# A change to a kernel

A Trainium2 kernel in raw Bass. Each change is traced through the code before it is run; then its result is given, and at the end why.

## The inputs

From the reference program:

~~~python
kernel_name = 'mk_lm_tower_d1_tok_ids768_r4_295233'
~~~

The reference program's inputs, by name, type and shape:

~~~text
x: int32 [32, 256]
mask_BS_i1_0: int32 [32, 256]
L0_tok_emb_word: float32 [8000, 192]
L0_tok_emb_pos: float32 [1024, 192]
L0_tok_emb_ln_s: float32 [192]
L0_tok_emb_ln_b: float32 [192]
L0_tok_Wq: float32 [4, 192, 192]
L0_tok_bq: float32 [4, 192]
L0_tok_Wk: float32 [4, 192, 192]
L0_tok_bk: float32 [4, 192]
L0_tok_Wv: float32 [4, 192, 192]
L0_tok_bv: float32 [4, 192]
L0_tok_Wo: float32 [4, 192, 192]
L0_tok_bo: float32 [4, 192]
L0_tok_ln1_s: float32 [4, 192]
L0_tok_ln1_b: float32 [4, 192]
L0_tok_W1: float32 [4, 192, 768]
L0_tok_b1: float32 [4, 768]
L0_tok_W2: float32 [4, 768, 192]
L0_tok_b2: float32 [4, 192]
L0_tok_ln2_s: float32 [4, 192]
L0_tok_ln2_b: float32 [4, 192]
L0_attn_W_attn: float32 [192, 576]
L0_attn_b_attn: float32 [576]
L0_attn_W_proj: float32 [192, 192]
L0_attn_b_proj: float32 [192]
L0_ffn_gate_weight: float32 [16, 192]
L0_ffn_Wg: float32 [16, 768, 192]
L0_ffn_Wu: float32 [16, 768, 192]
L0_ffn_Wd: float32 [16, 192, 768]
L0_ffn_Ws_g: float32 [384, 192]
L0_ffn_Ws_u: float32 [384, 192]
L0_ffn_Ws_d: float32 [192, 384]
~~~

## The kernel

This version passes the check below. Parts that the changes do not touch are left out, as marked.

~~~python
import numpy as np
import concourse.bass as bass
from concourse import mybir
from collections import namedtuple
from contextlib import ExitStack
F32 = mybir.dt.float32
BF16 = mybir.dt.bfloat16
I32 = mybir.dt.int32
ALU = mybir.AluOpType
ACT = mybir.ActivationFunctionType
AX = mybir.AxisListType.X
P = 128
D = 192
# ... lines 14 to 16 left out
S = 256
W = 64
T = S // P
FF = 768
FC = FF // P
FS = 384
FSC = FS // P
E = 16
NST = 2
# ... lines 26 to 29 left out
XROW = SIG0 + E
NEG_BAND = -1.0e30
NEG_KEY = -1.0e30
M_FLOOR = -4.0e9
SCALE = 0.25
ST = (0, 1)
BAND_COLS = [(0, 0, 192), (192, 64, 192)]
CAUSAL_Q = [(0, 0, 128), (128, 0, 256)]
CAUSAL_K = [(0, 0, 256), (256, 128, 128)]
SCOLS = 384
# ... lines 40 to 42 left out
TOK_BACK_LINKS = 6
MASK_LINKS = 1
# ... lines 45 to 50 stand in the diff
Turn = namedtuple("Turn", "s it pair wqk wv wb wf")
PROD = (6, 10, 13)
LEAD = 2
def constants():
    def cols(ranges, fn):
        m = np.zeros((P, SCOLS), np.float32)
        for t, (c, f0, w) in enumerate(ranges):
# ... lines 58 to 68 left out
    far = cols(BAND_COLS, lambda a, b: np.where((np.abs(a // W - b // W) <= 1) & (np.abs(a - b) > W), -NEG_BAND, 0.0))
# ... lines 70 to 84 left out
    before = same & (r[:, None] < r[None, :])
# ... lines 86 to 96 left out
def wait_apart(eng, sem, value, held, held_value):
    eng.lower_val(value)
    eng.wait_ge(held, held_value)
    eng.wait_ge(sem, value)
class Semaphores:
    def __init__(self, nc):
        self.nc, self.all = nc, []
    def __call__(self, name):
        self.all.append(self.nc.alloc_semaphore(name))
        return self.all[-1]
    def lift(self, sems):
        for s in sems:
            self.nc.sync.sem_inc(s, 1)
        self.nc.all_engine_barrier()
    def close(self):
        self.nc.clear_and_free_semaphores(self.all)
        self.nc.all_engine_barrier()
        self.all = []
class Phase:
    def __init__(self, sems, counts, tag, lifted):
        self.n, self.lifted = counts, lifted
        self.sem = {k: [sems(f"{tag}_{k}{s}") for s in ST] for k in counts}
        sems.lift([x for k in lifted for x in self.sem[k]])
    def value(self, key, it, k=None):
        n = self.n[key]
        return it * n + ((n if k is None else k) + (key in self.lifted))
    def wait(self, eng, key, s, it, k=None):
        assert k != 0 or key in self.lifted, key
        eng.wait_ge(self.sem[key][s], self.value(key, it, k))
    def wait_apart(self, eng, key, s, it, k, held, held_value):
        wait_apart(eng, self.sem[key][s], self.value(key, it, k), held, held_value)
    def inc(self, ins, key, s):
        ins.then_inc(self.sem[key][s], 16 if key in ("h_in", "am_in", "h_st", "x_st", "y_st", "s_st", "xp", "mr", "mT", "r_in") else 1)
def build(nc, a, out, B, L, V):
    ctx = ExitStack()
    with ctx:
        N = B * S
        NT = N // P
        PAIRS = B // NST
        NIT = L * PAIRS
        CAP = N // E * 2
        hbuf = nc.dram_tensor("hbuf", [(L + 1) * N + NST * S, D], F32, kind="Internal").ap()
        xs = nc.dram_tensor("xs", [N, XROW], F32, kind="Internal").ap()
# ... lines 140 to 274 stand in the diff
    NIT = L * PAIRS
    with ExitStack() as ctx:
        sb = lambda name, shape, dt: ctx.enter_context(nc.sbuf_tensor(name, shape, dt))
        sbs = lambda name, shape, dt: [sb(f"{name}{s}", shape, dt) for s in ST]
        sem = Semaphores(nc)
        banks = [ctx.enter_context(nc.psum_tensor(f"banks{s}", [P, 4, 512], F32)) for s in ST]
# ... lines 281 to 291 left out
        eye = sb("eye", [P, P], F32)
        eyeb = sb("eyeb", [P, P], BF16)
        maskf = sb("maskf", [P, 4, SCOLS], F32)
        maskb = sb("maskb", [P, 4, SCOLS], BF16)
        far = sb("far", [P, SCOLS + T], F32)
        rope = sb("rope", [P, T, 3, DH], F32)
        kb_i = sb("kb_i", [P, NT], I32)
        kb = sb("kb", [P, NT + T], F32)
        amc = sb("amc", [P, NT], F32)
        live = sb("live", [P, NT + T], F32)
        amp = sb("amp", [P, NT], F32)
        half = sb("half", [P, T], F32)
        hcur = sbs("hcur", [P, T, D], F32)
# ... lines 305 to 328 left out
        hout = sbs("hout", [P, T, D], F32)
        stt = sbs("stt", [P, T, 6], F32)
        mv = sbs("mv", [P, T, 2], F32)
        ve = sbs("ve", [P, T], F32)
# ... lines 333 to 338 stand in the diff
        sig = sbs("sig", [P, T, E], F32)
# ... lines 340 to 345 stand in the diff
            aT_ps=1, aT=1, wo_ps=1, var1=1, rstd1=1, h1=1, h1T_ps=1, h1T=1)
        ctx.callback(sem.close)
        layer_sems = Semaphores(nc)
        tok = Phase(layer_sems, dict(
# ... lines 350 to 355 stand in the diff
            for c in range(2):
                for t in range(T):
                    last = nc.tensor.transpose(dst[0:DC, c * S + t * P:c * S + (t + 1) * P],
                                               src[:, t, c * DC:(c + 1) * DC], eye[:])
            return last
        def pe_hidden_T(ph, pe, G, F, causal):
# ... lines 362 to 364 left out
            ph.wait(pe, "x0" if causal else "h_in", s, G.it)
# ... lines 366 to 429 left out
        def pe_products(ph, pe, K, g, kcols):
# ... lines 431 to 437 left out
            at = (g % 2) * S
# ... lines 439 to 478 left out
        def up_cols(ph, f):
            at = f * P if ph is tok else (f % 2) * FS + (f // 2) * P
# ... lines 481 to 701 left out
        class Chain:
            def __init__(self, ph, dve, turn, key):
                self.ph, self.dve, self.key, self.s, self.k = ph, dve, key, turn.s, 0
                self.base = turn.it * ph.n[key]
            def link(self, fn):
                if self.k:
                    self.wait()
                self.inc(fn())
            def inc(self, ins):
                self.k += 1
                ins.then_inc(self.ph.sem[self.key][self.s], 1)
            def wait(self):
                self.dve.wait_ge(self.ph.sem[self.key][self.s], self.base + self.k)
            def wait_apart(self, held, held_value):
                wait_apart(self.dve, self.ph.sem[self.key][self.s], self.base + self.k, held, held_value)
            def end(self):
                assert self.k == self.ph.n[self.key], (self.key, self.k)
# ... lines 719 to 798 left out
        def dve_row_max(ph, dve, F, p, qcols):
            s = F.s
            ph.wait(dve, "sc1", s, F.it, 2 * p + 2)
            src, at = banks[s][:, 2 * (p % 2):2 * (p % 2) + 2, :], slice(2 * p, 2 * p + 2)
# ... lines 803 to 838 left out
        def input_norm_begin(ph, dve, turn):
            ch = Chain(ph, dve, turn, "nl")
            ph.wait(dve, "h_in", turn.s, turn.it)
            norm_stats(ch, hcur[turn.s])
            norm_mean(ch)
            norm_var(ch, "var0", 1e-5)
# ... lines 845 to 851 stand in the diff
                dve_sums(ph, dve, bc, K, amp[:, bass.ds(K.pair * (NST * T) + s * T, T)])
                dve_divide(ph, dve, bc, K, True)
            if F:
# ... lines 855 to 860 stand in the diff
                bc.inc(nc.vector.tensor_tensor(flat_tok(h1[s]), bank[s][1][:, 0:2 * D], flat_tok(resid[s]), ALU.add))
                bc.wait()
# ... lines 863 to 868 left out
                bc.end()
            if G:
                ph.wait(dve, "qk", G.s, G.it)
                second = Chain(ph, dve, G, "sl")
# ... lines 873 to 878 stand in the diff
                ph.wait(dve, "w2_ps", b, B.it)
                ph.wait(dve, "hb2", b, B.it)
                ph.wait(dve, "h_st", b, B.it, 0)
                ph.inc(nc.vector.tensor_tensor(flat_tok(hout[b]), bank[1 - b][0][:, 0:2 * D], flat_tok(resid2[b]), ALU.add),
# ... lines 883 to 967 left out
        def pool_rstd(ph, pool, turn, var, done):
            s = turn.s
            ph.wait(pool, var, s, turn.it)
            ph.inc(nc.gpsimd.tensor_tensor(rstd[s][:], ve[s][:], half[:], ALU.pow), done, s)
        def pool_masks(ph, pool, F):
            s = F.s
            mc = Chain(ph, pool, F, "ml")
            ph.wait(pool, "am_in", s, F.it)
            ph.wait(pool, "h1", s, F.it, 0)
            mc.inc(nc.gpsimd.tensor_tensor(amb[s][:], far[:, 0:SCOLS], amb[s][:], ALU.mult))
# ... lines 978 to 986 stand in the diff
                pool.wait_ge(w_back, K.wb)
# ... lines 988 to 993 stand in the diff
            if F:
                input_rstd(ph, pool, F.s, F.it + 1)
            if K:
                pool_rstd(ph, pool, K, "var1", "rstd1")
        def sp_maxima(ph, sp, F, held, held_value):
# ... lines 999 to 1002 left out
            ph.wait_apart(sp, "mr", s, F.it, None, held, held_value)
            sp.wait_ge(held, held_value)
# ... lines 1005 to 1025 stand in the diff
                    turn(0, it, n, l))
            half_of(tok, eng, new(1, it + 2, 0), new(0, it + 2, 0), turn(1, it + 1, n + 1, l), turn(0, it + 1, n + 1, l),
                    turn(1, it, n, l))
            half_of(tok, eng, new(0, it + 3, 1), new(1, it + 2, 0), new(0, it + 2, 0), turn(1, it + 1, n + 1, l),
# ... lines 1030 to 1032 left out
        def causal_layer(eng, half_of, ph):
# ... lines 1034 to 1038 left out
            with eng.Fori(0, PAIRS - 2) as i:
                half_of(ph, eng, seq(0, i + 2), seq(1, i + 1), seq(0, i + 1), seq(1, i), seq(0, i))
                half_of(ph, eng, seq(1, i + 2), seq(0, i + 2), seq(1, i + 1), seq(0, i + 1), seq(1, i))
            n = PAIRS - 1
            half_of(ph, eng, None, seq(1, n), seq(0, n), seq(1, n - 1), seq(0, n - 1))
# ... lines 1044 to 1066 stand in the diff
                nc.vector.memset(stack[s][:, :, 1, :, DC + 1:DC + 3], -1.0).then_inc(c_ok, 1)
            nc.vector.memset(ve[0][:], 1.0).then_inc(c_ok, 1)
            nc.vector.memset(ve[1][:], 1.0).then_inc(c_ok, 1)
            for s in ST:
                nc.vector.memset(hTa[s][DC:DC + 1], 1.0)
# ... lines 1072 to 1097 stand in the diff
                    tok.wait_apart(sp, "h1", s, F.it, 0, c_in, 112)
                    rows = hbuf[bass.ds(F.it * (NST * S) + s * S, S), :]
                    tok.inc(sp.dma_start(resid[s][:], rows.rearrange("(t p) d -> p t d", p=P)), "r_in", s)
                def transposes(V, K):
# ... lines 1102 to 1104 left out
                    tok.wait_apart(sp, "stk", s, V.it, None, c_in, 112)
                    if K:
                        tok.wait(sp, "sc2", K.s, K.it)
                    sp.wait_ge(c_in, 112)
# ... lines 1109 to 1111 left out
                def load_masks(F):
                    tok.wait_apart(sp, "ms", F.s, F.it, None, c_in, 112)
                    load_am(F.pair + 1, F.s)
                def store(B):
                    s = B.s
                    tok.wait_apart(sp, "h2", s, B.it, None, c_in, 112)
                    rows = hbuf[bass.ds((B.it + PAIRS) * (NST * S) + s * S, S), :]
                    tok.inc(sp.dma_start(rows.rearrange("(t p) d -> p t d", p=P), hout[s][:]), "h_st", s)
                def load_qk(l):
                    sp.dma_start(wqk[:], a["wqkv"][bass.ds(l, 1), :, :, 0:2 * D].rearrange("o p c n -> (o p) c n")).then_inc(w_qk, 16)
                def load_v(l):
                    sp.dma_start(wv[:], a["wqkv"][bass.ds(l, 1), :, :, 2 * D:3 * D].rearrange("o p c n -> (o p) c n")).then_inc(w_v, 16)
                def load_back(l):
                    sp.dma_start(wo[:], a["wo"][bass.ds(l, 1)].rearrange("o p c n -> (o p) c n")).then_inc(w_back, 16)
                    sp.dma_start(vec[:], a["vec"][bass.ds(l, 1), 4 * D:7 * D].to_broadcast([P, 3 * D])).then_inc(w_back, 16)
                def load_ffn(l):
                    for dst, key in ((w1, "w1"), (w2, "w2")):
# ... lines 1129 to 1155 stand in the diff
                        tok.wait_apart(sp, "qk", 1, it + 1, None, c_in, 112)
                        load_qk(l + 1)
                    def next_v():
                        tok.wait_apart(sp, "v", 1, it + 1, None, c_in, 112)
                        load_v(l + 1)
# ... lines 1161 to 1168 stand in the diff
                    half(new(1, it + 2, 0), new(0, it + 2, 0), turn(1, it + 1, -1, l), turn(0, it + 1, n + 1, l),
                         turn(1, it, n, l))
                    half(new(0, it + 3, 1), new(1, it + 2, 0), new(0, it + 2, 0), turn(1, it + 1, n + 1, l),
                         turn(0, it + 1, n + 1, l), next_back)
                    half(new(1, it + 3, 1), new(0, it + 3, 1), new(1, it + 2, 0), new(0, it + 2, 0),
# ... lines 1174 to 1190 stand in the diff
                sp.wait_ge(w_v, 16 * (L + 1))
# ... lines 1192 to 1197 stand in the diff
                    sp.wait_ge(tok.sem["am_in"][s], 16 * (NIT + 1))
                    sp.wait_ge(tok.sem["xp"][s], 32 * NIT + 1)
                    sp.wait_ge(tok.sem["mr"][s], 16 * NIT)
                    sp.wait_ge(tok.sem["mT"][s], 16 * NIT)
# ... lines 1202 to 1217 stand in the diff
                token_layers(pe, tensor_token)
        layer_sems.close()
        car = Phase(sem, dict(
# ... lines 1221 to 1225 left out
        with nc.Block() as block:
            @block.sync
            def _(sp):
                sp.dma_start(gw[:], a["gw"]).then_inc(c_in, 16)
                def load_h(i, s):
                    rows = hbuf[bass.ds(i * (NST * S) + (L * N + s * S), S), :]
                    car.inc(sp.dma_start(hcur[s][:], rows.rearrange("(t p) d -> p t d", p=P)), "h_in", s)
                def sync_half(ph, sp, G, V, F, K, B):
                    if F:
# ... lines 1235 to 1237 left out
                        ph.wait_apart(sp, "h1", s, F.it, 0, c_in, 16 * 8)
                        rows = hbuf[bass.ds(F.it * (NST * S) + (L * N + s * S), S), :]
                        ph.inc(sp.dma_start(resid[s][:], rows.rearrange("(t p) d -> p t d", p=P)), "r_in", s)
                    if V:
# ... lines 1242 to 1244 left out
                        ph.wait_apart(sp, "stk", s, V.it, None, c_in, 16 * 8)
                        if K:
                            ph.wait(sp, "sc2", K.s, K.it)
                        sp.wait_ge(c_in, 16 * 8)
# ... lines 1249 to 1253 left out
                    if B:
                        s = B.s
                        rows = bass.ds(B.it * (NST * S) + s * S, S)
                        ph.wait(sp, "sig", s, B.it)
                        ph.inc(sp.dma_start(xs[rows, :].rearrange("(t p) d -> p t d", p=P), xr[s][:]), "x_st", s)
                        ph.wait_apart(sp, "sT", s, B.it, None, c_in, 16 * 8)
# ... lines 1260 to 1265 left out
                for s in ST:
                    for key, n in (("h_in", PAIRS + 1), ("x_st", PAIRS), ("s_st", PAIRS), ("y_st", PAIRS), ("xp", 2 * PAIRS),
                                   ("mr", PAIRS), ("mT", PAIRS), ("r_in", PAIRS)):
                        sp.wait_ge(car.sem[key][s], 16 * n + (key in car.lifted))
            @block.gpsimd
            def _(pool):
                for s in ST:
                    input_rstd(car, pool, s, 0)
                causal_layer(pool, pool_causal, car)
            @block.scalar
            def _(act):
                act.wait_ge(c_in, 16 * 8)
                causal_layer(act, scalar_causal, car)
            @block.vector
            def _(dve):
                dve.wait_ge(c_in, 16 * 8)
                for s in ST:
                    input_norm_begin(car, dve, Turn(s, 0, 0, None, None, None, None))
                    input_norm_end(car, dve, Turn(s, 0, 0, None, None, None, None))
                causal_layer(dve, vector_causal, car)
            @block.tensor
            def _(pe):
                pe.wait_ge(c_in, 16 * 8)
                causal_layer(pe, tensor_causal, car)
def route(nc, a, xs, sd, ids_d, out, N, CAP):
# ... lines 1291 to 1294 left out
    G = CAP // P
# ... lines 1296 to 1299 left out
    with ExitStack() as ctx:
        sem = Semaphores(nc)
# ... lines 1302 to 1304 left out
        before = sel("before", [P, P], F32)
# ... lines 1306 to 1331 left out
        sb = lambda name, shape, dt: ctx.enter_context(nc.sbuf_tensor("exp_" + name, shape, dt))
        eye = sb("eye_x", [P, P], F32)
# ... lines 1334 to 1360 left out
        chain, blk_in, blk_out, hl_ok, tr_ok, hlT_ok = (sem("s_chain"), sem("s_bin"), sem("s_bout"),
# ... lines 1362 to 1366 left out
        block = ctx.enter_context(nc.Block())
        @block.sync
        def _(sp):
# ... lines 1370 to 1399 left out
        def _(pool):
            def gather(i, u):
                wait_apart(pool, i_in[u], i * 16 + 16, eye_in, 16)
                for g in range(G):
                    pool.indirect_dma_start(xg[u][:, g, :], None, xs,
                                            bass.IndirectOffsetOnAxis(ap=idx[u][:, g:g + 1], axis=0)
                                            ).then_inc(g_in[u], 16)
            def scatter(i, u):
                if not (isinstance(i, int) and i * 2 + u == 0):
                    pool.wait_ge(y_st, (i * 2 + u) * (16 * G))
                for g in range(G):
                    if g % 2 == 0:
                        wait_apart(pool, y_ok, (i * 2 + u) * NX + (g // 2 + 2), eye_in, 16)
                    pool.indirect_dma_start(y_out, bass.IndirectOffsetOnAxis(ap=idx[u][:, g:g + 1], axis=0),
                                            yb[u][:, g, :], None, compute_op=ALU.add).then_inc(y_st, 16)
            pool.wait_ge(eye_in, 16)
            gather(0, 0)
            gather(0, 1)
            for u in U:
                scatter(0, u)
                gather(1, u)
            with pool.Fori(1, E // 2 - 1) as i:
                for u in U:
                    scatter(i, u)
                    gather(i + 1, u)
            for u in U:
                scatter(E // 2 - 1, u)
        @block.scalar
        def _(act):
            def read_xT(e):
                for k in range(1, NX, 2):
                    act.wait_ge(xT_ps, e * NX + k + 1)
                    nc.scalar.copy(xT[:, :, k * 2 * P:(k + 1) * 2 * P], ps_x[k % 2][:].rearrange("p (c n) -> p c n", c=2)
                                   ).then_inc(xT_s, 1)
            def gates(e):
                for k in range(NF):
                    act.wait_ge(g_ps, e * NF + k + 1)
                    act.wait_ge(hid_ok, e * NF + max(k, 1))
                    nc.scalar.activation(sg[k % 2][:], ps_g[k % 2][:], ACT.Silu).then_inc(sg_ok, 1)
            read_xT(0)
            with act.Fori(0, E // 2 - 1) as i:
                for u in U:
                    gates(i * 2 + u)
                    read_xT(i * 2 + (u + 1))
            gates(E - 2)
            read_xT(E - 1)
            gates(E - 1)
        @block.vector
        def _(dve):
# ... lines 1449 to 1468 left out
            def link(ins):
                n[0] += 1
                ins.then_inc(chain, 1)
                dve.wait_ge(chain, n[0])
# ... lines 1473 to 1583 left out
        def _(pe):
# ... lines 1585 to 1622 left out
            def gate_up(i, u):
# ... lines 1624 to 1627 left out
                def piece(n, c, top, start, stop):
# ... lines 1629 to 1635 left out
                    rows = slice(0, D64) if top else slice(D64, P)
# ... lines 1637 to 1654 left out
            def ids(j, u):
# ... lines 1656 to 1701 left out
def kernel(**inputs):
# ... lines 1703 to 1705 left out
    tok = {k[len("L0_tok_"):]: v for k, v in g.items() if k.startswith("L0_tok_")}
    B = g["x"].shape[0]
    L = tok["Wq"].shape[0]
    V = tok["emb_word"].shape[0]
# ... lines 1710 to 1744 left out
~~~

## The check

Each version is built for the chip and then run in the instruction-level simulator with its race detector on. The run must end, and the outputs must be finite and agree with the reference within bounds. A version can fail by a data race, a semaphore race, a deadlock, NaN or inf, wrong values, a read of memory that it has not written, or a refusal by the build. The simulator fills memory that was never written with NaN and refuses most reads of bytes that still belong to an earlier tile. The race detector takes semaphore waits and drains, with what follows from them, as order. Queue order serves between TensorE's matmuls and transposes, except in the row-tile case below; on another engine it does not order a compute instruction's write after an earlier compute instruction's read, whatever the distance. It also counts as data races, when nothing orders them, two engines on one PSUM bank and 32-partition quadrant, reads included; two matmuls from different row tiles of one tiling mode into one bank and quadrant; and two Pool instructions in which different Q7 cores both read or both write the same 16 partitions, the cores being counted from each operand's start partition. A wait on an engine's compute instruction covers its earlier compute instructions. Most reads of SBUF or PSUM bytes last written under another tensor's name are refused, padding included.

## Change 1, to the kernel above

~~~diff
--- before.py
+++ after.py
@@ -45,6 +45,9 @@
 FFN_LINKS = 3
 CAUSAL_BACK_LINKS = 5
 SCORE_LINKS = 1
+EMBED_LINKS = 4
+FIRST_LINKS = 15
+EMBED_AHEAD = 2
 NPAIR = 3
 UP_BEGIN = (0, 1, 2)
 UP_REST = (3, 4, 5)
@@ -140,135 +143,9 @@
         sd = nc.dram_tensor("sd", [E, N], F32, kind="Internal").ap()
         am_d = nc.dram_tensor("am_d", [B + NST, SCOLS], F32, kind="Internal").ap()
         ids_d = nc.dram_tensor("ids_d", [E, CAP], I32, kind="Internal").ap()
-        embed(nc, a, hbuf, am_d, B, V, (L + 1) * N)
-        tower(nc, a, hbuf, am_d, xs, sd, out, B, L)
+        tower(nc, a, hbuf, am_d, xs, sd, out, B, L, V)
         route(nc, a, xs, sd, ids_d, out, N, CAP)
-def embed(nc, a, hbuf, am_d, B, V, HROWS):
-    N = B * S
-    NT = N // P
-    G = 4
-    STEPS = NT // G
-    PAST = 2
-    MASK_LINKS = 15
-    with ExitStack() as ctx:
-        sb = lambda name, shape, dt: ctx.enter_context(nc.sbuf_tensor("emb_" + name, shape, dt))
-        sem = Semaphores(nc)
-        ids_raw = sb("ids_raw", [P, NT], I32)
-        idf = sb("idf", [P, NT], F32)
-        neg = sb("neg", [P, NT], F32)
-        ids = sb("ids", [P, NT], I32)
-        emb = sb("emb", [P, NT, D], F32)
-        pos = sb("pos", [P, T, D], F32)
-        lnw = sb("lnw", [P, 2 * D], F32)
-        st = [sb(f"st{u}", [P, G, 6], F32) for u in range(2)]
-        mv = [sb(f"mv{u}", [P, G, 2], F32) for u in range(2)]
-        ve = [sb(f"ve{u}", [P, G], F32) for u in range(2)]
-        half = sb("half", [P, G], F32)
-        rstd = [sb(f"rstd{u}", [P, G], F32) for u in range(2)]
-        z = [sb(f"z{u}", [P, G, D], F32) for u in range(2)]
-        mi = sb("mi", [B, S], I32)
-        PADW = S + 2 * W
-        mw = [sb("mw0", [B, PADW], F32), sb("mw1", [B, PADW], F32)]
-        in_sem, row_sem, mask_sem, am_st = sem("e_in"), sem("e_row"), sem("e_mask"), sem("e_amst")
-        ids_ok, gathered = sem("e_ids"), [sem(f"e_gath{g}") for g in range(STEPS)]
-        chain, var_ok, rstd_ok, z_ok, z_out, const_ok = (sem("e_chain"), sem("e_var"), sem("e_rstd"), sem("e_z"),
-                                                         [sem(f"e_zout{u}") for u in range(2)], sem("e_const"))
-        ctx.callback(sem.close)
-        block = ctx.enter_context(nc.Block())
-        @block.sync
-        def _(sp):
-            sp.dma_start(ids_raw[:], a["x"].rearrange("b (t p) -> p (b t)", p=P), allow_slow_non_contiguous=True).then_inc(in_sem, 16)
-            sp.dma_start(pos[:], a["emb_pos"].rearrange("(t p) d -> p t d", p=P)).then_inc(row_sem, 16)
-            sp.dma_start(lnw[:], a["emb_ln"].to_broadcast([P, 2 * D])).then_inc(row_sem, 16)
-            sp.dma_start(mi[:], a["mask"]).then_inc(mask_sem, 16)
-            sp.wait_ge(chain, MASK_LINKS)
-            for c, f0, w in BAND_COLS:
-                sp.dma_start(am_d[0:B, c:c + w], mw[0][:, f0:f0 + w]).then_inc(am_st, 16)
-                sp.dma_start(am_d[B:B + NST, c:c + w], mw[0][0:NST, f0:f0 + w]).then_inc(am_st, 16)
-            for g in range(STEPS):
-                sp.wait_ge(z_ok, g + 1)
-                rows = hbuf[g * G * P:(g + 1) * G * P, :]
-                sp.dma_start(rows.rearrange("(t p) d -> p t d", p=P), z[g % 2][:]).then_inc(z_out[g % 2], 16)
-                if g == 0:
-                    rows = hbuf[HROWS:HROWS + G * P, :]
-                    sp.dma_start(rows.rearrange("(t p) d -> p t d", p=P), z[0][:]).then_inc(z_out[0], 16)
-            for u in range(2):
-                sp.wait_ge(z_out[u], 16 * (STEPS // 2 + (u == 0)))
-            sp.wait_ge(am_st, 64)
-        @block.gpsimd
-        def _(pool):
-            nc.gpsimd.memset(half[:], -0.5).then_inc(const_ok, 1)
-            pool.wait_ge(ids_ok, 1)
-            for g in range(STEPS + PAST):
-                if g < STEPS:
-                    for t in range(g * G, (g + 1) * G):
-                        pool.indirect_dma_start(emb[:, t, :], None, a["emb_word"],
-                                                bass.IndirectOffsetOnAxis(ap=ids[:, t:t + 1], axis=0)
-                                                ).then_inc(gathered[g], 16)
-                if g == PAST:
-                    pool.wait_ge(const_ok, 1)
-                if g >= PAST:
-                    u = (g - PAST) % 2
-                    pool.wait_ge(var_ok, g - PAST + 1)
-                    nc.gpsimd.tensor_tensor(rstd[u][:], ve[u][:], half[:], ALU.pow).then_inc(rstd_ok, 1)
-        @block.vector
-        def _(dve):
-            n = [0]
-            def link(ins):
-                n[0] += 1
-                ins.then_inc(chain, 1)
-                dve.wait_ge(chain, n[0])
-            dve.wait_ge(in_sem, 16)
-            link(nc.vector.tensor_copy(idf[:], ids_raw[:]))
-            link(nc.vector.tensor_scalar(neg[:], idf[:], 0.0, float(V), ALU.is_lt, ALU.mult))
-            link(nc.vector.tensor_tensor(idf[:], idf[:], neg[:], ALU.add))
-            link(nc.vector.tensor_scalar(idf[:], idf[:], 0.0, float(V - 1), ALU.max, ALU.min))
-            nc.vector.tensor_copy(ids[:], idf[:]).then_inc(ids_ok, 1)
-            link(nc.vector.memset(mw[0][:], 0.0))
-            dve.wait_ge(mask_sem, 16)
-            link(nc.vector.tensor_scalar(mw[0][:, W:W + S], mi[:], 0, None, ALU.is_gt))
-            src = 0
-            for sh in (1, 2, 4, 8, 16, 32, 64):
-                width = PADW - sh
-                nc.vector.tensor_copy(mw[1 - src][:, width:PADW], mw[src][:, width:PADW])
-                link(nc.vector.tensor_tensor(mw[1 - src][:, 0:width], mw[src][:, 0:width],
-                                             mw[src][:, sh:sh + width], ALU.max))
-                src = 1 - src
-            link(nc.vector.tensor_tensor(mw[0][:, 0:S], mw[1][:, 0:S], mw[1][:, 1:S + 1], ALU.max))
-            link(nc.vector.tensor_scalar(mw[0][:, 0:S], mw[0][:, 0:S], -1.0, 1.0, ALU.mult, ALU.add))
-            assert n[0] == MASK_LINKS, n
-            dve.wait_ge(row_sem, 32)
-            def moments(g):
-                u, e = g % 2, emb[:, g * G:(g + 1) * G, :]
-                e4 = e.rearrange("p (c t) d -> p c t d", t=T)
-                dve.wait_ge(gathered[g], 16 * G)
-                link(nc.vector.tensor_tensor(e4, e4, pos[:].unsqueeze(1).to_broadcast([P, G // T, T, D]), ALU.add))
-                for t in range(G):
-                    last = nc.vector.bn_stats(st[u][:, t, :], e[:, t, :])
-                link(last)
-                for t in range(G):
-                    last = nc.vector.bn_aggr(mv[u][:, t, :], st[u][:, t, :])
-                link(last)
-                nc.vector.tensor_scalar(ve[u][:], mv[u][:, :, 1], 1e-12, None, ALU.add).then_inc(var_ok, 1)
-            def normalise(g):
-                u, e = g % 2, emb[:, g * G:(g + 1) * G, :]
-                for t in range(G):
-                    last = nc.vector.scalar_tensor_tensor(e[:, t, :], e[:, t, :], mv[u][:, t, 0:1], lnw[:, 0:D],
-                                                          ALU.subtract, ALU.mult)
-                link(last)
-                dve.wait_ge(rstd_ok, g + 1)
-                if g >= 2:
-                    dve.wait_ge(z_out[u], 16 * (g // 2 + (u == 0)))
-                for t in range(G):
-                    last = nc.vector.scalar_tensor_tensor(z[u][:, t, :], e[:, t, :], rstd[u][:, t:t + 1], lnw[:, D:2 * D],
-                                                          ALU.mult, ALU.add)
-                last.then_inc(z_ok, 1)
-            moments(0)
-            for g in range(STEPS):
-                if g + 1 < STEPS:
-                    moments(g + 1)
-                normalise(g)
-def tower(nc, a, hbuf, am_d, xs, sd, out, B, L):
+def tower(nc, a, hbuf, am_d, xs, sd, out, B, L, V):
     N = B * S
     NT = N // P
     PAIRS = B // NST
@@ -333,6 +210,21 @@
         rstd = sbs("rstd", [P, T], F32)
         shift = sbs("shift", [P, T], F32)
         zero = sb("zero", [P, 1], F32)
+        ids_raw = sb("ids_raw", [P, NT], I32)
+        idf = sb("idf", [P, NT], F32)
+        neg = sb("neg", [P, NT], F32)
+        ids = sb("ids", [P, NT + T], I32)
+        pos = sb("pos", [P, T, D], F32)
+        lnw = sb("lnw", [P, 2 * D], F32)
+        est = sbs("est", [P, T, 6], F32)
+        emv = sbs("emv", [P, T, 2], F32)
+        eve = sbs("eve", [P, T], F32)
+        erstd = sbs("erstd", [P, T], F32)
+        ring = sbs("ring", [P, T, D], F32)
+        now = sbs("now", [P, T], I32)
+        PADW = S + 2 * W
+        mi = sb("mi", [B, S], I32)
+        mw = [sb("mw0", [B, PADW], F32), sb("mw1", [B, PADW], F32)]
         spare = sbs("spare", [P, 2], F32)
         gw = sb("gw", [P, 2, E], F32)
         xr = sbs("xr", [P, T, XROW], F32)
@@ -340,6 +232,9 @@
         sT = sbs("sT", [E, S], F32)
         w_qk, w_v, w_back, w_ffn = sem("w_qk"), sem("w_v"), sem("w_back"), sem("w_ffn")
         c_in, c_ok, kb_ok, half_ok = sem("c_in"), sem("c_ok"), sem("kb_ok"), sem("half_ok")
+        ids_in, row_in, mask_in, am_st, ids_ok, first = (sem("ids_in"), sem("row_in"), sem("mask_in"), sem("am_st"), sem("ids_ok"),
+                                                         sem("first"))
+        gathered, z_ok, z_out = [[sem(f"{key}{s}") for s in ST] for key in ("gathered", "z_ok", "z_out")]
         common = dict(
             h_in=16, r_in=16, hT_ps=1, hT=1, qk_ps=2, v_ps=1, qk=2, v=1, stk=1, xp=32,
             qh=2, sc1=NH, mx=NH // 2, m=1, mr=16, mT=16, sc2=NH, p=NH, pv=NH, ot=1, otT_ps=2, att=1,
@@ -350,6 +245,7 @@
             common, tb=2, am_in=16, ms=1, ml=MASK_LINKS, hb2=1, w1_ps=FC, g=FC, w2_ps=1, r2=1, var2=1, rstd2=1, h2=1,
             h_st=16, sl=TOK_STACK_LINKS, fl=MAX_LINKS, bl=TOK_BACK_LINKS, b2=FFN_LINKS), "t",
             ("h1", "h1T", "r2", "h_st", "xp", "tb"))
+        em = Phase(layer_sems, dict(el=EMBED_LINKS, var=1, rstd=1, now=1), "e", ())
         flat_tok = lambda x: x[:].rearrange("p t d -> p (t d)")
         flat_pT = lambda s: pT[s][:].rearrange("p a b -> p (a b)")
         def pe_transposes(src, dst):
@@ -845,7 +741,42 @@
             ch.end()
         def input_norm_end(ph, dve, turn):
             norm_scale(Chain(ph, dve, turn, "nl"), turn.it, hcur[turn.s], h1[turn.s], "rstd0", "x0")
-        def vector_token(ph, dve, G, V, F, K, B):
+        def embed_rows(X):
+            return (hcur if isinstance(X.it, int) and X.it == 0 else ring)[X.s]
+        def embed_moments(dve, X):
+            s, x, ch = X.s, embed_rows(X), Chain(em, dve, X, "el")
+            dve.wait_ge(gathered[s], X.it * (16 * T) + 16 * T)
+            ch.inc(nc.vector.tensor_tensor(x[:], x[:], pos[:], ALU.add))
+            ch.wait()
+            for t in range(T):
+                last = nc.vector.bn_stats(est[s][:, t, :], x[:, t, :])
+            ch.inc(last)
+            ch.wait()
+            for t in range(T):
+                last = nc.vector.bn_aggr(emv[s][:, t, :], est[s][:, t, :])
+            ch.inc(last)
+            ch.wait()
+            em.inc(nc.vector.tensor_scalar(eve[s][:], emv[s][:, :, 1], 1e-12, None, ALU.add), "var", s)
+            return ch
+        def embed_normalise(dve, X, ch):
+            s, x = X.s, embed_rows(X)
+            for t in range(T):
+                last = nc.vector.scalar_tensor_tensor(x[:, t, :], x[:, t, :], emv[s][:, t, 0:1], lnw[:, 0:D],
+                                                      ALU.subtract, ALU.mult)
+            ch.inc(last)
+            em.wait(dve, "rstd", s, X.it)
+            ch.wait()
+            for t in range(T):
+                last = nc.vector.scalar_tensor_tensor(x[:, t, :], x[:, t, :], erstd[s][:, t:t + 1], lnw[:, D:2 * D],
+                                                      ALU.mult, ALU.add)
+            ch.end()
+            if x is hcur[s]:
+                last.then_inc(tok.sem["h_in"][s], 16)
+            else:
+                last.then_inc(z_ok[s], 1)
+        def vector_token(ph, dve, G, V, F, K, B, X=None):
+            if X and K:
+                ec = embed_moments(dve, X)
             if K:
                 s = K.s
                 bc = Chain(ph, dve, K, "bl")
@@ -855,6 +786,8 @@
                 dve_maxima(ph, dve, Chain(ph, dve, F, "fl"), F)
             if G:
                 dve_rest(ph, dve, G)
+            if X and K:
+                embed_normalise(dve, X, ec)
             if K:
                 ph.wait(dve, "wo_ps", s, K.it)
                 ph.wait(dve, "r_in", s, K.it)
@@ -873,6 +806,8 @@
                 dve_second(ph, dve, second, G)
                 second.end()
                 dve_stack(ph, dve, G, bass.ds(G.pair * (NST * T) + G.s * T, T))
+            if X and not K:
+                embed_normalise(dve, X, embed_moments(dve, X))
             if B:
                 b = B.s
                 fc = Chain(ph, dve, B, "b2")
@@ -978,9 +913,23 @@
             mc.wait()
             ph.inc(nc.gpsimd.tensor_tensor(mseq[s][:], maskf[:, 1, :], amb[s][:], ALU.add), "ms", s)
             mc.end()
-        def pool_token(ph, pool, G, V, F, K, B):
+        def pool_gather(pool, X):
+            s = X.s
+            if not (isinstance(X.it, int) and X.it < 2):
+                pool.wait_ge(z_out[s], X.it * 16 + 16)
+            em.inc(nc.gpsimd.tensor_copy(now[s][:], ids[:, bass.ds(X.it * (NST * T) + s * T, T)]), "now", s)
+            em.wait(pool, "now", s, X.it)
+            for t in range(T):
+                pool.indirect_dma_start(embed_rows(X)[:, t, :], None, a["emb_word"],
+                                        bass.IndirectOffsetOnAxis(ap=now[s][:, t:t + 1], axis=0)).then_inc(gathered[s], 16)
+        def pool_embed_rstd(pool, X):
+            em.wait(pool, "var", X.s, X.it)
+            em.inc(nc.gpsimd.tensor_tensor(erstd[X.s][:], eve[X.s][:], half[:], ALU.pow), "rstd", X.s)
+        def pool_token(ph, pool, G, V, F, K, B, X=None):
             if F:
                 pool_masks(ph, pool, F)
+            if X:
+                pool_embed_rstd(pool, X)
             if K:
                 s = K.s
                 pool_rstd(ph, pool, K, "var1", "rstd1")
@@ -988,6 +937,8 @@
                 ph.wait(pool, "h1", s, K.it)
                 ph.inc(nc.gpsimd.tensor_tensor(resid2[s][:], h1[s][:], B2.unsqueeze(1).to_broadcast([P, T, D]), ALU.add),
                        "hb2", s)
+            if X:
+                pool_gather(pool, embed_turn(1 - X.s, X.it + X.s))
             if B:
                 pool_rstd(ph, pool, B, "var2", "rstd2")
         def pool_causal(ph, pool, G, V, F, K, B):
@@ -1005,21 +956,34 @@
             ph.inc(sp.dma_start(qkT[s][DC + 1:DC + 3, 0:NH, :], mrT[s][0:2 * NH].rearrange("p t c -> p (t c)")), "mT", s)
         def turn(s, it, pair, layer):
             return Turn(s, it, pair, (layer + 1) * 16, (layer + 1) * 16, (layer + 1) * 32, (layer + 1) * 64)
-        def token_layers(eng, half_of):
-            half_of(tok, eng, turn(0, 0, 0, 0), None, None, None, None)
-            half_of(tok, eng, turn(1, 0, 0, 0), turn(0, 0, 0, 0), None, None, None)
-            half_of(tok, eng, turn(0, 1, 1, 0), turn(1, 0, 0, 0), turn(0, 0, 0, 0), None, None)
-            half_of(tok, eng, turn(1, 1, 1, 0), turn(0, 1, 1, 0), turn(1, 0, 0, 0), turn(0, 0, 0, 0), None)
-            with eng.Fori(0, L - 1) as l:
+        def embed_turn(s, it):
+            return Turn(s, it, None, None, None, None, None)
+        def token_layers(eng, half_of, embeds=False):
+            X = lambda s, it: (embed_turn(s, it + EMBED_AHEAD),) if embeds else ()
+            half_of(tok, eng, turn(0, 0, 0, 0), None, None, None, None, *X(0, 0))
+            half_of(tok, eng, turn(1, 0, 0, 0), turn(0, 0, 0, 0), None, None, None, *X(1, 0))
+            half_of(tok, eng, turn(0, 1, 1, 0), turn(1, 0, 0, 0), turn(0, 0, 0, 0), None, None, *X(0, 1))
+            half_of(tok, eng, turn(1, 1, 1, 0), turn(0, 1, 1, 0), turn(1, 0, 0, 0), turn(0, 0, 0, 0), None, *X(1, 1))
+            if embeds:
+                with eng.Fori(0, PAIRS - 2 - EMBED_AHEAD) as i:
+                    two_halves(eng, half_of, 0, i, X)
+                with eng.Fori(PAIRS - 2 - EMBED_AHEAD, PAIRS - 2) as i:
+                    two_halves(eng, half_of, 0, i)
+                layer_end(eng, half_of, 0, False)
+            with eng.Fori(1 if embeds else 0, L - 1) as l:
                 token_layer(eng, half_of, l, False)
             token_layer(eng, half_of, L - 1, True)
+        def two_halves(eng, half_of, l, i, X=lambda s, it: ()):
+            it = l * PAIRS + i
+            half_of(tok, eng, turn(0, it + 2, i + 2, l), turn(1, it + 1, i + 1, l), turn(0, it + 1, i + 1, l),
+                    turn(1, it, i, l), turn(0, it, i, l), *X(0, it + 2))
+            half_of(tok, eng, turn(1, it + 2, i + 2, l), turn(0, it + 2, i + 2, l), turn(1, it + 1, i + 1, l),
+                    turn(0, it + 1, i + 1, l), turn(1, it, i, l), *X(1, it + 2))
         def token_layer(eng, half_of, l, last):
             with eng.Fori(0, PAIRS - 2) as i:
-                it = l * PAIRS + i
-                half_of(tok, eng, turn(0, it + 2, i + 2, l), turn(1, it + 1, i + 1, l), turn(0, it + 1, i + 1, l),
-                        turn(1, it, i, l), turn(0, it, i, l))
-                half_of(tok, eng, turn(1, it + 2, i + 2, l), turn(0, it + 2, i + 2, l), turn(1, it + 1, i + 1, l),
-                        turn(0, it + 1, i + 1, l), turn(1, it, i, l))
+                two_halves(eng, half_of, l, i)
+            layer_end(eng, half_of, l, last)
+        def layer_end(eng, half_of, l, last):
             n, it = PAIRS - 2, l * PAIRS + (PAIRS - 2)
             new = lambda s, it, pair: None if last else turn(s, it, pair, l + 1)
             half_of(tok, eng, new(0, it + 2, 0), turn(1, it + 1, n + 1, l), turn(0, it + 1, n + 1, l), turn(1, it, n, l),
@@ -1044,23 +1008,37 @@
             half_of(ph, eng, None, None, seq(1, n), seq(0, n), seq(1, n - 1))
             half_of(ph, eng, None, None, None, seq(1, n), seq(0, n))
             half_of(ph, eng, None, None, None, None, seq(1, n))
-        def setup_dve(dve):
-            dve.wait_ge(c_in, 16 * 7)
-            nc.vector.tensor_copy(eyeb[:], eye[:]).then_inc(c_ok, 1)
-            nc.vector.tensor_copy(maskb[:], maskf[:]).then_inc(c_ok, 1)
-            nc.vector.memset(kb[:, NT:], 0.0).then_inc(c_ok, 1)
-            nc.vector.tensor_scalar(kb[:, 0:NT], kb_i[:], 0, -NEG_KEY, ALU.is_gt, ALU.mult).then_inc(kb_ok, 1)
-            nc.vector.memset(live[:, NT:], 1.0)
-            nc.vector.tensor_scalar(live[:, 0:NT], amc[:], -1.0, 1.0, ALU.mult, ALU.add)
-            nc.vector.tensor_tensor(amp[:].rearrange("p (b t) -> p b t", t=T), amc[:].rearrange("p (b t) -> p b t", t=T),
-                                    far[:, SCOLS:].unsqueeze(1).to_broadcast([P, NT // T, T]), ALU.mult)
-            dve.wait_ge(kb_ok, 1)
-            nc.vector.tensor_scalar(kb[:, 0:NT], kb[:, 0:NT], NEG_KEY, None, ALU.add).then_inc(c_ok, 1)
+        def first_dve(dve):
+            n = [0]
+            def link(ins):
+                n[0] += 1
+                ins.then_inc(first, 1)
+                dve.wait_ge(first, n[0])
+            dve.wait_ge(ids_in, 16)
+            nc.vector.memset(ids[:, NT:], 0)
+            link(nc.vector.tensor_copy(idf[:], ids_raw[:]))
+            link(nc.vector.tensor_scalar(neg[:], idf[:], 0.0, float(V), ALU.is_lt, ALU.mult))
+            link(nc.vector.tensor_tensor(idf[:], idf[:], neg[:], ALU.add))
+            link(nc.vector.tensor_scalar(idf[:], idf[:], 0.0, float(V - 1), ALU.max, ALU.min))
+            nc.vector.tensor_copy(ids[:, 0:NT], idf[:]).then_inc(ids_ok, 1)
+            link(nc.vector.memset(mw[0][:], 0.0))
+            dve.wait_ge(mask_in, 16)
+            link(nc.vector.tensor_scalar(mw[0][:, W:W + S], mi[:], 0, None, ALU.is_gt))
+            src = 0
+            for sh in (1, 2, 4, 8, 16, 32, 64):
+                width = PADW - sh
+                nc.vector.tensor_copy(mw[1 - src][:, width:PADW], mw[src][:, width:PADW])
+                link(nc.vector.tensor_tensor(mw[1 - src][:, 0:width], mw[src][:, 0:width],
+                                             mw[src][:, sh:sh + width], ALU.max))
+                src = 1 - src
+            link(nc.vector.tensor_tensor(mw[0][:, 0:S], mw[1][:, 0:S], mw[1][:, 1:S + 1], ALU.max))
+            link(nc.vector.tensor_scalar(mw[0][:, 0:S], mw[0][:, 0:S], -1.0, 1.0, ALU.mult, ALU.add))
+            assert n[0] == FIRST_LINKS, n
             for s in ST:
                 nc.vector.memset(vaug[s][:], 0.0)
                 nc.vector.memset(mrow[s][:], 0.0)
                 nc.vector.memset(stack[s][:, :, :, :, DC:], 0.0).then_inc(kb_ok, 1)
-            dve.wait_ge(kb_ok, 3)
+            dve.wait_ge(kb_ok, 2)
             for s in ST:
                 nc.vector.memset(vaug[s][:, :, :, DH:DH + 1], 1.0)
                 nc.vector.memset(stack[s][:, :, 0, :, DC:DC + 1], 1.0)
@@ -1072,26 +1050,61 @@
                 nc.vector.memset(hT[s][DC:DC + 1], 1.0)
             nc.vector.memset(zero[:], 0.0)
             nc.vector.memset(rstd[0][:], 1.0).then_inc(c_ok, 1)
+            dve.wait_ge(row_in, 32)
+        def setup_dve(dve):
+            dve.wait_ge(c_in, 16 * 7)
+            nc.vector.tensor_copy(eyeb[:], eye[:]).then_inc(c_ok, 1)
+            nc.vector.tensor_copy(maskb[:], maskf[:]).then_inc(c_ok, 1)
+            nc.vector.memset(kb[:, NT:], 0.0).then_inc(c_ok, 1)
+            nc.vector.tensor_scalar(kb[:, 0:NT], kb_i[:], 0, -NEG_KEY, ALU.is_gt, ALU.mult).then_inc(kb_ok, 1)
+            nc.vector.memset(live[:, NT:], 1.0)
+            nc.vector.tensor_scalar(live[:, 0:NT], amc[:], -1.0, 1.0, ALU.mult, ALU.add)
+            nc.vector.tensor_tensor(amp[:].rearrange("p (b t) -> p b t", t=T), amc[:].rearrange("p (b t) -> p b t", t=T),
+                                    far[:, SCOLS:].unsqueeze(1).to_broadcast([P, NT // T, T]), ALU.mult)
+            dve.wait_ge(kb_ok, 3)
+            nc.vector.tensor_scalar(kb[:, 0:NT], kb[:, 0:NT], NEG_KEY, None, ALU.add).then_inc(c_ok, 1)
             dve.wait_ge(c_ok, 9)
         with nc.Block() as block:
             @block.sync
             def _(sp):
+                sp.dma_start(ids_raw[:], a["x"].rearrange("b (t p) -> p (b t)", p=P), allow_slow_non_contiguous=True).then_inc(ids_in, 16)
+                sp.dma_start(mi[:], a["mask"]).then_inc(mask_in, 16)
+                sp.dma_start(pos[:], a["emb_pos"].rearrange("(t p) d -> p t d", p=P)).then_inc(row_in, 16)
+                sp.dma_start(lnw[:], a["emb_ln"].to_broadcast([P, 2 * D])).then_inc(row_in, 16)
                 sp.dma_start(eye[:], a["c_eye"]).then_inc(c_in, 16)
                 sp.dma_start(maskf[:], a["c_masks"].rearrange("m p c -> p m c")).then_inc(c_in, 16)
                 sp.dma_start(far[:], a["c_far"]).then_inc(c_in, 16)
                 sp.dma_start(rope[:], a["c_rope"]).then_inc(c_in, 16)
                 sp.dma_start(kb_i[:], a["mask"].rearrange("b (t p) -> p (b t)", p=P), allow_slow_non_contiguous=True).then_inc(c_in, 16)
-                for t in range(T):
-                    c = BAND_COLS[t][0] + t * P - BAND_COLS[t][1]
-                    sp.dma_start(amc[:].rearrange("p (b t) -> p b t", t=T)[:, :, t], am_d[0:B, c:c + P].rearrange("b p -> p b"),
-                                 allow_slow_non_contiguous=True).then_inc(c_in, 16)
+                def set_up():
+                    sp.wait_ge(first, FIRST_LINKS)
+                    for c, f0, w in BAND_COLS:
+                        sp.dma_start(am_d[0:B, c:c + w], mw[0][:, f0:f0 + w]).then_inc(am_st, 16)
+                        sp.dma_start(am_d[B:B + NST, c:c + w], mw[0][0:NST, f0:f0 + w]).then_inc(am_st, 16)
+                    sp.wait_ge(am_st, 64)
+                    for t in range(T):
+                        c = BAND_COLS[t][0] + t * P - BAND_COLS[t][1]
+                        sp.dma_start(amc[:].rearrange("p (b t) -> p b t", t=T)[:, :, t], am_d[0:B, c:c + P].rearrange("b p -> p b"),
+                                     allow_slow_non_contiguous=True).then_inc(c_in, 16)
                 def load_h(it_in, s):
                     rows = hbuf[bass.ds(it_in * (NST * S) + s * S, S), :]
                     tok.inc(sp.dma_start(hcur[s][:], rows.rearrange("(t p) d -> p t d", p=P)), "h_in", s)
                 def load_am(pair, s):
                     tok.inc(sp.dma_start(amb[s][:], am_d[bass.ds(pair * NST + s, 1), :].to_broadcast([P, SCOLS])), "am_in", s)
-                def load_hidden(G):
+                def first_rows(s):
+                    sp.wait_ge(tok.sem["h_in"][s], 16)
+                    for r in (0, (L + 1) * N):
+                        rows = hbuf[r + s * S:r + (s + 1) * S, :]
+                        sp.dma_start(rows.rearrange("(t p) d -> p t d", p=P), hcur[s][:]).then_inc(z_out[s], 16)
+                def store_rows(X):
+                    s = X.s
+                    wait_apart(sp, z_ok[s], X.it, c_in, 112)
+                    rows = hbuf[bass.ds(X.it * (NST * S) + s * S, S), :]
+                    sp.dma_start(rows.rearrange("(t p) d -> p t d", p=P), ring[s][:]).then_inc(z_out[s], 16)
+                def load_hidden(G, embedded):
                     tok.wait_apart(sp, "hT_ps", G.s, G.it, None, c_in, 112)
+                    if embedded:
+                        wait_apart(sp, z_out[G.s], G.it * 16 + 48, c_in, 112)
                     load_h(G.it + 1, G.s)
                 def load_residual(F):
                     s = F.s
@@ -1129,27 +1142,30 @@
                         sp.dma_start(dst[:], a[key][bass.ds(l, 1)].rearrange("o p c n -> (o p) c n")).then_inc(w_ffn, 16)
                     sp.dma_start(vec2[:], a["vec"][bass.ds(l, 1), 7 * D:9 * D].to_broadcast([P, 2 * D])).then_inc(w_ffn, 16)
                     sp.dma_start(b1[:], a["b1"][bass.ds(l, 1)].rearrange("o p n -> (o p) n")).then_inc(w_ffn, 16)
-                def half(G, V, F, K, B, load=None):
+                def half(G, V, F, K, B, load=None, embedded=False, X=None):
                     if F:
                         load_residual(F)
                     if V:
                         transposes(V, K)
                     if G:
-                        load_hidden(G)
+                        load_hidden(G, embedded)
                     if F:
                         sp_maxima(tok, sp, F, c_in, 112)
                         load_masks(F)
+                    if X:
+                        store_rows(X)
                     if load:
                         load()
                     if B:
                         store(B)
-                def layer(l, last):
-                    def two(i, load=None):
+                X = lambda s, it: embed_turn(s, it + EMBED_AHEAD)
+                def layer(l, last, embeds=False):
+                    def two(i, load=None, embedded=False, embed=False):
                         it = l * PAIRS + i
                         half(turn(0, it + 2, i + 2, l), turn(1, it + 1, i + 1, l), turn(0, it + 1, i + 1, l),
-                             turn(1, it, i, l), turn(0, it, i, l))
+                             turn(1, it, i, l), turn(0, it, i, l), None, embedded, X(0, it + 2) if embed else None)
                         half(turn(1, it + 2, i + 2, l), turn(0, it + 2, i + 2, l), turn(1, it + 1, i + 1, l),
-                             turn(0, it + 1, i + 1, l), turn(1, it, i, l), load)
+                             turn(0, it + 1, i + 1, l), turn(1, it, i, l), load, embedded, X(1, it + 2) if embed else None)
                     n, it = PAIRS - 2, l * PAIRS + (PAIRS - 2)
                     new = lambda s, it, pair: None if last else turn(s, it, pair, l + 1)
                     def next_qk():
@@ -1161,8 +1177,14 @@
                     def next_back():
                         tok.wait_apart(sp, "hb2", 1, it + 1, None, c_in, 112)
                         load_back(l + 1)
-                    with sp.Fori(0, PAIRS - 3) as i:
-                        two(i)
+                    if embeds:
+                        with sp.Fori(0, PAIRS - 2 - EMBED_AHEAD) as i:
+                            two(i, None, True, True)
+                        for i in range(PAIRS - 2 - EMBED_AHEAD, PAIRS - 3):
+                            two(i, None, True)
+                    else:
+                        with sp.Fori(0, PAIRS - 3) as i:
+                            two(i)
                     two(PAIRS - 3, next_qk)
                     half(new(0, it + 2, 0), turn(1, it + 1, n + 1, l), turn(0, it + 1, -1, l), turn(1, it, n, l),
                          turn(0, it, n, l), next_v)
@@ -1174,17 +1196,22 @@
                          turn(1, it + 1, n + 1, l))
                     load_ffn(l + 1)
                 load_qk(0)
+                load_v(0)
+                set_up()
                 for s in ST:
-                    load_h(0, s)
                     load_am(0, s)
-                load_v(0)
+                for s in ST:
+                    first_rows(s)
+                for s in ST:
+                    store_rows(embed_turn(s, 1))
                 load_back(0)
                 load_ffn(0)
-                half(turn(0, 0, 0, 0), None, None, None, None)
-                half(turn(1, 0, 0, 0), turn(0, 0, 0, 0), None, None, None)
-                half(turn(0, 1, 1, 0), turn(1, 0, 0, 0), turn(0, 0, 0, 0), None, None)
-                half(turn(1, 1, 1, 0), turn(0, 1, 1, 0), turn(1, 0, 0, 0), turn(0, 0, 0, 0), None)
-                with sp.Fori(0, L - 1) as l:
+                half(turn(0, 0, 0, 0), None, None, None, None, None, True, X(0, 0))
+                half(turn(1, 0, 0, 0), turn(0, 0, 0, 0), None, None, None, None, True, X(1, 0))
+                half(turn(0, 1, 1, 0), turn(1, 0, 0, 0), turn(0, 0, 0, 0), None, None, None, True, X(0, 1))
+                half(turn(1, 1, 1, 0), turn(0, 1, 1, 0), turn(1, 0, 0, 0), turn(0, 0, 0, 0), None, None, True, X(1, 1))
+                layer(0, False, True)
+                with sp.Fori(1, L - 1) as l:
                     layer(l, False)
                 layer(L - 1, True)
                 sp.wait_ge(w_qk, 16 * (L + 1))
@@ -1192,6 +1219,8 @@
                 sp.wait_ge(w_back, 32 * (L + 1))
                 sp.wait_ge(w_ffn, 64 * (L + 1))
                 for s in ST:
+                    sp.wait_ge(gathered[s], 16 * T * (PAIRS + 1 - s))
+                    sp.wait_ge(z_out[s], 16 * (PAIRS + 1))
                     sp.wait_ge(tok.sem["h_st"][s], 16 * NIT + 1)
                     sp.wait_ge(tok.sem["h_in"][s], 16 * (NIT + 1))
                     sp.wait_ge(tok.sem["r_in"][s], 16 * NIT)
@@ -1202,16 +1231,30 @@
             @block.gpsimd
             def _(pool):
                 nc.gpsimd.memset(half[:], -0.5).then_inc(half_ok, 1)
+                pool.wait_ge(ids_ok, 1)
+                for it in range(2):
+                    for s in ST:
+                        pool_gather(pool, embed_turn(s, it))
                 pool.wait_ge(half_ok, 1)
+                for it in range(2):
+                    for s in ST:
+                        pool_embed_rstd(pool, embed_turn(s, it))
+                pool_gather(pool, embed_turn(0, 2))
                 pool.wait_ge(c_ok, 9)
-                token_layers(pool, pool_token)
+                token_layers(pool, pool_token, True)
             @block.scalar
             def _(act):
                 token_layers(act, scalar_token)
             @block.vector
             def _(dve):
-                setup_dve(dve)
-                token_layers(dve, vector_token)
+                first_dve(dve)
+                for it in range(2):
+                    ec = [embed_moments(dve, embed_turn(s, it)) for s in ST]
+                    for s in ST:
+                        embed_normalise(dve, embed_turn(s, it), ec[s])
+                    if it == 0:
+                        setup_dve(dve)
+                token_layers(dve, vector_token, True)
             @block.tensor
             def _(pe):
                 pe.wait_ge(c_ok, 9)
~~~

### Trace

1. The hunks, in order.
 - Constants: `EMBED_LINKS`, `FIRST_LINKS`, `EMBED_AHEAD` added.
 - `embed` removed and its work moved into `tower`, which gains `V`.
 - SBUF: `ids_raw, idf, neg, ids, pos, lnw, est, emv, eve, erstd, ring, now, mi, mw` added.
 - Semaphores: `ids_in, row_in, mask_in, am_st, ids_ok, first` and the pairs `gathered, z_ok, z_out`; phase `em` (el=4, var, rstd, now).
 - DVE: `embed_moments`, `embed_normalise`, optional `X` in `vector_token`.
 - Pool: `pool_gather`, `pool_embed_rstd`, optional `X`.
 - Loops: `two_halves` and `layer_end` split out; layer 0 is peeled for engines that embed.
 - Setup: `first_dve` split from `setup_dve`; `kb_ok` waits become 2 and 3.
 - SP: `set_up`, `first_rows`, `store_rows`, and a `z_out` wait in `load_hidden`; final waits added.
 - Pool and DVE prologues for pairs 0 and 1.

2. Trip counts of X. The four peeled halves give `it` 2, 2, 3, 3. The loop `Fori(0, PAIRS - 2 - EMBED_AHEAD)` gives i+4, last i = PAIRS-5, so PAIRS-1. With the prologue's 0 and 1, every pair is normalised once per `s`. SP uses the same ranges, and its python tail `range(PAIRS-4, PAIRS-3)` is one trip with `embedded` on. This agrees with the other engines.

3. `z_out[s]`. `first_rows` adds 32 and `store_rows(it)` brings it to 32+16·it. `load_hidden` reads block G.it+1, whose store gives 48+16·G.it, the value waited for. For G.it=0 exactly three stores have been issued, and `store_rows(2)` comes after `load_hidden` in the same half, so no later store can fill the count. Last: 32+16(PAIRS-1) = 16(PAIRS+1), as the final wait says. The overwrite of `hcur[s]` by `load_h(1)` is also behind this wait, so the first stores have read it. `load_residual` of block F.it follows the `load_hidden` that waited for that block.

4. DVE counts. `el`: add, bn_stats, bn_aggr, subtract-scale are four, equal to `EMBED_LINKS`. `first`: 4 id links, memset, is_gt, seven shifts, max, final scalar are 15. `c_ok`: eyeb, maskb, the kb tail, kb, two stacks, two ve, rstd are 9. `kb_ok`: the stack memsets give 2, then the kb write gives 3. Each wait is on work issued earlier on that engine. `h_in` gets 16 from DVE at pair 0, which matches `Phase.value`; the increment of 16 on a Vector instruction is unusual. The Trainium skill says compute semaphores increment by 1, with no stated build check shown, so a small doubt stays.

5. Is `erstd` or `emv` overwritten too early? Pool writes `erstd` for the next pair only after `var` of that pair, a later Vector instruction than the read. `emv` is read by the first scale (waited by `ch.wait`) and by nothing later. These are ordered.

6. Progress. Pool's `pool_gather(0,2)` waits for `z_out[0]` ≥ 48. SP gets there after `set_up` (needs `first`=15), `h_in` from pair 0, and `z_ok[0]` ≥ 1. DVE reaches that through `setup_dve`, whose seven `c_in` DMAs are issued by SP before `first_rows`. Pool has already issued pairs 0 and 1 and their powers. There is no cycle. In the steady halves Pool waits for SP's store of the preceding half, which needs DVE's normalise of that half, and that needs the earlier Pool power. This also advances.

7. Gather indices. The last gather is (0, PAIRS), reading `ids[:, NT:NT+T]`, which is memset to 0 before `ids_ok`. `gathered[0]` ends at 32(PAIRS+1) and `gathered[1]` at 32·PAIRS, as SP waits. In range.

8. The prologue on Pool: `for it in range(2): for s in ST: pool_gather(...)`. The guard is `if not (isinstance(X.it, int) and X.it < 2): pool.wait_ge(z_out[s], ...)`, so pairs 0 and 1 wait for nothing. By hand:
 - copy ids to `now[0]` (pair 0), wait `now`=1, two indirect DMAs that take offsets from `now[0]`;
 - copy to `now[1]`, wait, two DMAs from `now[1]`;
 - copy ids to `now[0]` again (pair 1), wait, two DMAs.
 The question is what orders the third copy after the first pair's DMAs have read `now[0]`. The data destinations differ (`hcur[0]`, then `ring[0]`), but the offset tile is the same. Nothing waits for `gathered[0]` on Pool. The only wait between is on the copy into `now[1]`, an engine instruction; it says nothing of a DMA's completion. If the offset read belongs to the DMA, the write to `now[0]` is unordered with it. For pair 2 onward the `z_out` wait closes this through gather, normalise, store; for pair 1 it does not.

9. Could that be closed by Q7 software reading the offsets at issue? The Trainium skill's DMA page has descriptors built by Q7 cores, so the wait on `now[1]`'s copy might cover a Pool-side read. Which of the two the detector takes is not settled by printed lines. The fault stays possible, with `now[1]` the same.

10. `gathered[0]` in the same prologue. Pairs 0 and 1 put four DMAs on it without a wait: values 32 and 64. DVE waits `X.it*32 + 32` = 32 for pair 0 while pair 1's two may be in flight. The Trainium skill's page "DMA: Bandwidth & Descriptors" says two DMAs in flight on one semaphore let early engine completions of the later one fill the count. So 32 does not prove that `hcur[0]` has landed. The removed `embed` had one semaphore per step, `sem(f"e_gath{g}")`, which went with the block. DVE's add on `hcur[0]` can therefore run beside the gather's write: a semaphore race by form and a data race by effect. Only this first pair is exposed; later gathers wait through `z_out`.

11. Space and names: new tiles are about 14 KiB per partition. The tower's total is left out, so no sum can be formed.

12. Weighing. Everything steady-state balances. The prologue has two holes: `now[s]` rewritten while pair 0's indirect DMAs may still read it, and `gathered[s]` shared by two pairs in flight. The rewrite comes first, right after pair 0's gathers are issued, before DVE reaches its wait. The forecast is a data race on `now[0]`, with the semaphore race on `gathered[0]` as the next candidate. A pass would need both to be tolerated.

Verdict before the run: it fails with a data race (chance of passing: 27 in 100).

### Result

The version failed with a data race.

~~~text
RaceCondition: Single-core race (core 0)
WRITE(now0) without proper synchronization with prior op READ(now0) that updates gathered0 to 16, but this WRITE only waited on gathered0 >= 0.
Prior Instruction I-1349 :  PL DMACopy out=[dt.float32@hcur0_set:[[384, 128], [1, 192]]] in=[dt.float32@in_emb_word_set:[[192, 8000], [1, 192]], dt.int32@now0_set:[[2, 128], [1, 1]], R[Pool_last_index_1347]] queue=qPoolDynamic mode=Copy oob_is_err=True cce_op=AluOpType.bypass single_packet=False ant_dge_precooked=False  update:S[gathered0]+=16
Current Instruction I-1361 :  PL TensorCopy out=[dt.int32@now0_set:[[2, 128], [1, 2]]] in=[dt.int32@ids_set+4:[[66, 128], [1, 2]]]  update:S[e_now0]++1
~~~

## Trying a fix

Step 8 found this fault. The message's current instruction I-1361 is the pair 1 copy into `now0` (`ids_set+4`), and I-1349 is a pair 0 gather into `hcur0_set` that still reads `now0`; the writer had waited only on `gathered0 >= 0`. The same hole stands for `now[1]`, and step 10's shared `gathered[s]` has the same cure.

~~~diff
--- before.py
+++ after.py
@@ -918,4 +918,6 @@
             if not (isinstance(X.it, int) and X.it < 2):
                 pool.wait_ge(z_out[s], X.it * 16 + 16)
+            elif X.it == 1:
+                pool.wait_ge(gathered[s], 16 * T)
             em.inc(nc.gpsimd.tensor_copy(now[s][:], ids[:, bass.ds(X.it * (NST * T) + s * T, T)]), "now", s)
             em.wait(pool, "now", s, X.it)
~~~

Both pair 0 gathers add 16 each, so 32 proves that they have read `now[s]` and landed. Pair 1's increments then follow the counted ones, which makes the Vector wait for 32 sound as well. Pool waits only for DMAs already issued, so no cycle arises; counts and space are unchanged. Later pairs are ordered through `z_out[s]`. The remaining risks are the increment of 16 on a Vector instruction and faults in steady halves that the early stop hid. Chance of passing: 77 in 100.

The patched version passed the check.

The pass confirms that the added wait orders the rewrite of `now[s]` and that no other fault stops the check; it was not run on a chip. The patch cures the fault, for both values of `s`, and also ends the sharing of `gathered[s]` by two pairs in flight, though no run tested that alone. It gives up the prologue's overlap of the first pair's gathers with the second's on the same `s`.

## Why change 1 failed

The race detector did not take the copy's place in the Pool queue, or the wait on the copy into `now[1]`, as ordering this write after the DMA's read. It wanted a wait that covers the DMA's completion, and it counts the offset tile among what an indirect DMA reads. Before the change, `embed` took the offsets straight from `ids[:, t:t + 1]`, which was not rewritten once the gathers had begun, and each step had a semaphore of its own.

The effect on a chip is unclear. The Trainium skill's DMA page has Q7 cores compute the descriptors, and its GPSIMD statements make each Q7 strict FIFO. The completed copy into `now[1]`, waited for in between, may therefore already cover the offset read. That was not run.

Sharing `gathered[s]` is a separate hazard: a later DMA's early engine increments can fill the count that an earlier one is waited on for, as that page measured on trn2. An increment that the wait does not count is safe once it is ordered after the counted ones, and the added wait gives that order.

The trace in hindsight. Step 8 decided it, naming the exact write and read. Step 11 is false: "about 14 KiB" should be 11,448 bytes unpadded, with NT = 64 from the message's `ids` row of 66. The result settles step 9 for the checker: the offset read lasts until the DMA's update. The patched version keeps the Vector increment of 16 and passes, so step 4's doubt closes for the check. Step 10's fault is real by the code but is not what the message reports; the same wait removes it.

To carry over. When an indirect DMA's offset tile is reused, check that each rewrite is ordered after the earlier DMA's completion, above all in prologue trips that skip the steady-state wait. Where DMAs in flight share one semaphore, a wait for the sum of all of them is sound. For a smaller count, check that the increments it does not count are ordered after the wait or after the counted ones.
